# A change to a kernel

A Trainium2 kernel in raw Bass. Each change is traced through the code before it is run; then its result is given, and at the end why.

## The inputs

From the reference program:

~~~python
kernel_name = 'mk_xattn_ffn_d1_seqx_r8_e2d1ea'
~~~

The reference program's inputs, by name, type and shape:

~~~text
x: float32 [4, 256, 128]
ctx_768: float32 [4, 1601, 96]
L0_xattn_Wq: float32 [128, 512]
L0_xattn_Wk: float32 [96, 512]
L0_xattn_Wv: float32 [96, 512]
L0_xattn_Wo: float32 [512, 128]
L0_xattn_bo: float32 [128]
L0_ffn_router_w: float32 [128, 8]
L0_ffn_router_b: float32 [8]
L0_ffn_sw1: float32 [128, 256]
L0_ffn_sb1: float32 [256]
L0_ffn_sw2: float32 [256, 128]
L0_ffn_sb2: float32 [128]
L0_ffn_rw1: float32 [8, 128, 256]
L0_ffn_rb1: float32 [8, 256]
L0_ffn_rw2: float32 [8, 256, 128]
L0_ffn_rb2: float32 [8, 128]
~~~

## The kernel

This version passes the check below. Parts that the changes do not touch are left out, as marked.

~~~python
from contextlib import ExitStack
import concourse.bass as bass
from concourse import mybir
P = 128
WARM = 22
REST_1 = 7
REST_2 = 6
TOP = 2
RING = 3
LAG = 2
LEAD = 2.5
SLOTS = 6
ALU = mybir.AluOpType
ACT = mybir.ActivationFunctionType
F32 = mybir.dt.float32
F32R = mybir.dt.float32r
AX = mybir.AxisListType
LN_EPS = 1e-5
def key_units(chunks):
    return [list(range(c, min(c + 2, chunks))) for c in range(0, chunks, 2)]
PE_US = {"scores": 0.7, "v": 0.7, "values": 0.43, "max": 0.19, "g": 0.71, "shift": 0.44, "sums": 0.43, "y": 1.75,
         "yt": 0.22, "xt": 0.22, "xn": 0.5, "router": 1.35, "wrow": 0.44}
DVE_US = {"max": 0.51, "g": 1.45, "shift": 0.72, "sums": 2.3, "y": 0.5, "yt": 1.8, "norm": 1.6, "xt": 0.95,
          "xn": 1.5, "router": 0.5, "rank": 2.6, "wrow": 0.7, "stats": 1.3, "normal": 1.6}
EXP_US, COPY_US, TILING_US, HOP_US = 1.0, 0.6, 0.2, 0.08
def plan(batches, pairs, chunks, heads_per_pair, tiles, blocks, halves, experts):
    units = key_units(chunks)
    n_units = len(units)
    order = [(b, p) for b in range(batches) for p in range(pairs)]
    tasks = [("g", 0, 0)]
    n_v0 = 0
    late = []
    for n, (b, p) in enumerate(order):
# ... lines 34 to 50 left out
        if n == 0:
            tasks.insert(8, ("m", 1))
            rest = [("v0", c) for c in range(n_v0, chunks)]
            tasks += rest[:2] + [("shift", b, p)] + rest[2:] + [("g",) + order[1]]
            start = len(tasks)
            late = []
        if n + 1 == len(order):
# ... lines 58 to 64 left out
    main, held = [], []
    for n, (b, p) in enumerate(order):
        for u, unit in enumerate(units):
# ... lines 68 to 81 left out
            for ago in (1, 2, 3, 4):
# ... lines 83 to 86 left out
                for x in behind.get((u, ago), []):
                    name = x[1][0] if x[0] == "ring" else x[0]
                    if name == "sums":
                        main.append(("ring", ("sums", qb, qp)))
                    elif qp == pairs - 1 and name in ("y", "yt", "xt"):
                        main.append(("ring", (name, qb)))
                    elif qp == pairs - 1 and name == "norm":
# ... lines 94 to 97 left out
    def event(task):
        return task if task[0] in ("v0", "stats", "normal", "m") else ("ring", task)
# ... lines 100 to 105 left out
    def ready(task):
        return max_end.get(task[1:3], 0.0) if task[0] == "shift" else 0.0
    def put(x):
# ... lines 109 to 114 left out
                act = max(act, pe + HOP_US) + COPY_US
                free.append(act + HOP_US)
                return
        if name in DVE_US:
            dve = max(dve, pe + HOP_US) + DVE_US[name] if x[0] == "ring" else dve + DVE_US[name]
        if x[0] == "ring":
            free.append(dve + HOP_US)
# ... lines 122 to 125 left out
    last = None
    for x in main:
        kind, w = x
# ... lines 129 to 155 left out
                split.add(w[0])
        last = kind
    return out
def plan_experts(experts, chunks, halves, last_pair):
    b = last_pair[0]
    last = halves - 1
    per = (experts + 1) * chunks
    parts = [(None,)] * last + [(0, 1)]
    amid = {0: [("ring", ("sums",) + last_pair)], 2: [("ring", ("y", b))], 5: [("ring", ("xt", b))],
            6: [("ring", ("router", last)), ("exp", last)], 7: [("rank", last), ("best", last)]}
    behind = {2: [("ring", ("yt", b))], 3: [("norm", b)]}
    out, n, waiting, weighted = [], 0, [], []
    for h in range(halves):
        for turn, e in enumerate([experts] + list(range(experts))):
            new = list(range(n, n + chunks))
            out += [("first", i) for i in new]
            if e < experts:
                out.append(("ring", ("spread", h, e)))
            out += [("weigh", i) for i in new if e < experts]
            if h == 0:
                out += amid.get(turn, [])
            out += [("split", i) for i in weighted]
            weighted = new
            waiting.append(new)
            if len(waiting) > LAG:
                out += [("second", (i, part)) for i in waiting.pop(0) for part in parts[i // per]]
            if h == 1 and turn == 0:
                out.append(("ring", ("wrow", last)))
            if h and turn == LAG - 1:
                out.append(("out", (h - 1, None)))
            if h and turn == LAG:
                out.append(("ring", ("back", h - 1, None)))
            if h == 0:
                out += behind.get(turn, [])
            n += chunks
    out += [("split", i) for i in weighted]
    rest = [i for new in waiting for i in new]
    out += [("second", (i, 0)) for i in rest] + [("out", (last, 0))]
    out += [("second", (i, 1)) for i in rest[:-chunks]] + [("ring", ("back", last, 0))]
    out += [("second", (i, 1)) for i in rest[-chunks:]]
    return out + [("out", (last, 1)), ("ring", ("back", last, 1))]
def build(nc, x, ctxT, WqkT, Wv, Wo, bo, router_w, router_b, sw1, sb1, sw2, sb2, rw1, rb1, rw2, rb2, out):
    B, S, D = x.shape
    C, L = ctxT.shape[1:]
    INNER = Wv.shape[1]
    E, _, H = rw1.shape
    DH = 64
    HEADS = INNER // DH
    PAIRS = HEADS // 2
    T = S // P
    NT = B * T
    FULL = L // P
    REST = L - FULL * P
    CH = FULL + 1
    UNITS = key_units(CH)
    NU = len(UNITS)
    ROWC = C
    BLOCKS = 4
    BW = -(-L // BLOCKS)
    BW += BW % 2
    SCALE = float(DH) ** -0.5
    NE = E + 1
    HK = H // P
    HALF = 512
    NHALF = B * S // HALF
    TH = HALF // P
    WLO = 32
# ... lines 223 to 225 left out
    ring_no = {w: k for k, w in enumerate(ring_list)}
    sorts = [[w for w in ring_list if w[0] == name] for name in ("v", "back")]
    sorts.append([w for w in ring_list if w[0] not in ("v", "back", "spread")])
    nth = {w: k for some in sorts for k, w in enumerate(some)}
    def quarter(i):
        return slice(i * BW, min((i + 1) * BW, L))
    def unit_no(b, p, u):
        return (b * PAIRS + p) * NU + u
    with ExitStack() as ctx:
        def sb(name, shape, dt=F32):
            return ctx.enter_context(nc.sbuf_tensor(name, shape, dt))
        def sem(name):
            return ctx.enter_context(nc.semaphore(name))
        ident = sb("ident", [P, P])
        x_sb = sb("x_sb", [P, NT, D])
        x1 = x_sb
        xn = sb("xn", [P, NT, D])
        stats = sb("stats", [P, NT, 6])
        mv = sb("mv", [P, NT, 2])
        veps = sb("veps", [P, NT])
        rstd = sb("rstd", [P, NT])
        neg_half = sb("neg_half", [P, NT])
        xnT_hi = sb("xnT_hi", [P, B * S], F32R)
        xnT_lo = sb("xnT_lo", [P, B * S], F32R)
        raw = sb("raw", [P, NE * HK * D])
# ... lines 251 to 272 left out
        psum_keys = work[:, 0, :].rearrange("p (a b c) -> p a b c", a=2, b=2)
        ones = sb("ones", [P, DH])
        o_raw = sb("o_raw", [P, S])
        oT = work[:, 1, :].rearrange("p (a b c) -> p a b c", a=2, b=PAIRS)
# ... lines 277 to 291 left out
        logit = sb("logit", [P, TH, E])
        neg_lmax = sb("neg_lmax", [P, TH])
        lexp = sb("lexp", [P, TH, E])
        lsum = sb("lsum", [P, TH])
        rsum = sb("rsum", [P, TH])
        rprob = sb("rprob", [P, TH, E + 8])
        top8 = sb("top8", [P, TH, 8])
        low = sb("low", [P, TH, E + 8])
        weight = sb("weight", [P, TH, E])
        wrow = early[:].rearrange("p (t r) -> p t r", t=NT)
        wT = sb("wT", [P, B * S], F32R)
        w_hi = sb("w_hi", [P, TH, E], F32R)
        outT = xn[:].rearrange("p t d -> p (t d)")
        out_sb = x_sb
        HID = (B * PAIRS * NU - (6 if SLOTS == 6 else 4)) % SLOTS
        hid = probs[:, HID:HID + 2].rearrange("p a b c -> p (a b) c")
        HIDW = (HID + 2) % SLOTS
# ... lines 309 to 311 left out
        SPLITS = hid_hi.shape[1]
        def w2_lo(e):
            per = L // (HK * D)
            t = (ctxT_hi_all, ctxT_lo_all)[e // per]
            return t[:, B % 2, e % per * HK * D:(e % per + 1) * HK * D].rearrange("p (k d) -> p k d", k=HK)
        ps = ctx.enter_context(nc.psum_tensor("ps", [P, 8, 512], F32))
        def s_bank(n, c):
            return ps[:, 2 * (n % 2) + c, :]
        def ring(k):
            return ps[:, 4 + k % RING, :]
        o_bank = ps[:, 4 + RING, 0:S]
        HB = 3
        def out_bank(h, part):
            return ps[:, 3, :] if part is None else ps[:, (4 + RING, 3)[part], 0:S]
        def tokens(h, part):
            return slice(h * HALF, (h + 1) * HALF) if part is None else slice(h * HALF + part * S, h * HALF + part * S + S)
        ctx_hi_ready, ctx_lo_ready = sem("ctx_hi_ready"), sem("ctx_lo_ready")
        wv_hi_ready, w2_hi_ready = sem("wv_hi_ready"), sem("w2_hi_ready")
        g_hi_ready, rden_ready, ranked = sem("g_hi_ready"), sem("rden_ready"), sem("ranked")
        wrow_zero = sem("wrow_zero")
# ... lines 332 to 340 left out
        rstd_ready = sem("rstd_ready")
        var_ready = sem("var_ready")
        dve_done = sem("dve_done")
        setup_filled = sem("setup_filled")
        setup_taken = sem("setup_taken")
        xn_ready = sem("xn_ready")
        s_bias_turned = sem("bias_turned")
        ring_filled = sem("ring_filled")
        ring_taken = sem("ring_taken")
        max_ready = sem("max_ready")
        scores_ready = sem("scores_ready")
        probs_ready = sem("probs_ready")
        values_done = sem("values_done")
        summed = sem("summed")
        o_raw_ready = sem("o_raw_ready")
        v0_filled, v0_taken = sem("v0_filled"), sem("v0_taken")
        first_ready = sem("first_ready")
        logit_ready, lexp_ready, w_ready = sem("logit_ready"), sem("lexp_ready"), sem("w_ready")
# ... lines 359 to 361 left out
        w2_done = sem("w2_done")
        outT_taken = sem("outT_taken")
        acc_done, out_ready, s_out = sem("acc_done"), sem("out_ready"), sem("stored")
        def taken(w):
            if w[0] == "v":
                return v_taken, nth[w] + 1
            if w[0] == "back":
                return out_ready, nth[w] + 1
            if w[0] == "spread":
                return hidw_ready, weighed[items.index((w[1], w[2], HK - 1))]
            return ring_taken, nth[w] + 1
        def activations(n):
            return hid[:, n % 4, :] if items[n][1] == E else hid_w[:, n % 8, :]
        def m_parts(i):
            bank, n = ((0, 1), (2, PAIRS - 1))[i]
            hi, lo = (m.rearrange("p (a two) c -> p two a c", two=2)[:, :, i:i + n, :] for m in (m_hi, m_lo))
            return hi, lo, ps[:, bank:bank + 2, 0:n * C].rearrange("p two (a c) -> p two a c", a=n)
        block = ctx.enter_context(nc.Block())
        items = [(h, e, k) for h in range(NHALF) for e in [E] + list(range(E)) for k in range(HK)]
        NI = len(items)
        LAST_LO = NI - HK
        weighed, count = {}, 0
        for n, (h, e, k) in enumerate(items):
            count += e < E
            weighed[n] = count
        LAST_UNIT = B * PAIRS * NU
        LAST_PAIR = (B - 1, PAIRS - 1)
        HID_UNITS = LAST_UNIT - 4 if SLOTS == 6 else LAST_UNIT - 2
        HID_SUMS = (B * PAIRS - 1) * (NU - 1) + HID_UNITS - (LAST_UNIT - NU) - 1
        assert HID + 2 <= SLOTS and HIDW + 4 <= SLOTS and (HID_UNITS - 1) % SLOTS == HID + 1
        def add_probabilities(ops, engine, then_own, w):
            b, p, u, _ = w
            n, pair = unit_no(b, p, u), b * PAIRS + p
            acc = psum_keys[:, pair % 2]
            if u == 0:
                return
            engine.wait_ge(summed, pair * (NU - 1) + u - 1)
            engine.wait_ge(probs_ready, n + 1)
            pr = probs[:, n % SLOTS]
            if u == 1:
                if pair >= 2:
                    engine.wait_ge(ring_filled, ring_no[("sums",) + divmod(pair - 2, PAIRS)] + 1)
                ops.tensor_tensor(acc, probs[:, (n - 1) % SLOTS], pr, ALU.add).then_inc(summed, 1)
            elif u < NU - 1:
                ops.tensor_tensor(acc, acc, pr, ALU.add).then_inc(summed, 1)
            else:
                then_own(ops.tensor_tensor(acc[:, 0], acc[:, 0], acc[:, 1], ALU.add))
                ops.tensor_tensor(acc[0:REST, 0], acc[0:REST, 0], pr[0:REST, 0], ALU.add).then_inc(summed, 1)
        @block.sync
        def _(sp):
            xv = x_sb[:].rearrange("p (b j) d -> p b (j d)", j=T)
            xd = x.rearrange("b (p j) d -> p b (j d)", j=T)
            def load_ctx(b):
                if b:
                    sp.wait_ge(ctx_lo_ready, BLOCKS * b)
                for i in range(1 if b else BLOCKS):
                    cs = slice(0, L) if b else quarter(i)
                    sp.dma_start(ctx_raw[:, cs], ctxT[b][:, cs]).then_inc(s_ctx[b] if b else s_ctx0[i], 16)
# ... lines 420 to 455 left out
        def _(pool):
            g = nc.gpsimd
            done = [0]
            def own(ins):
                done[0] += 1
                ins.then_inc(pool_done, 1)
            def then_own(ins):
                own(ins)
                pool.wait_ge(pool_done, done[0])
            def inverse_roots(tiles, round_no):
                pool.wait_ge(var_ready, round_no)
                g.tensor_tensor(rstd[:, tiles], veps[:, tiles], neg_half[:, tiles], ALU.pow).then_inc(rstd_ready, 1)
            own(g.memset(ones[:], 1.0))
            own(g.memset(neg_half[:], -0.5))
            then_own(g.memset(ident[:], 0.0))
# ... lines 471 to 475 left out
            def low_part(b, i):
                pool.wait_ge(ctx_hi_ready, BLOCKS * b + i + 1)
                cs = quarter(i)
                g.tensor_tensor(ctxT_lo[:, b % 2, cs], ctx_raw[:, cs], ctxT_hi[0:C, b % 2, cs].bitcast(F32),
                                ALU.subtract).then_inc(ctx_lo_ready, 1)
            low_part(0, 0)
            pool.wait_ge(s_wv, 16)
# ... lines 483 to 497 left out
            then_own(g.tensor_copy(rw_hi[:], rw_sb[:]))
            g.tensor_tensor(w1_lo[:], w1_sb, w1_hi[:].bitcast(F32), ALU.subtract).then_inc(w_split, 1)
            g.tensor_tensor(rw_lo[:], rw_sb[:], rw_hi[:].bitcast(F32), ALU.subtract).then_inc(w_split, 1)
            pool.wait_ge(setup_filled, 3)
            g.memset(wrow, 0.0).then_inc(wrow_zero, 1)
            pool.wait_ge(wrow_zero, 1)
            g.memset(wrow[:, :, E:E + 1], 1.0).then_inc(wrow_zero, 1)
            pool.wait_ge(w_split, 3)
            pool.wait_ge(wrow_zero, 2)
            for kind, w in steps:
                if kind == "ctx":
                    low_part(*w)
                if kind == "best":
                    pool.wait_ge(ranked, w + 1)
                    then_own(g.tensor_tensor(weight[:], rprob[:, :, 0:E], low[:, :, 0:E], ALU.subtract))
                    then_own(g.tensor_copy(w_hi[:], weight[:]))
                    hi = w_hi[:].bitcast(F32)
                    wr = wrow[:, w * TH:(w + 1) * TH, :]
                    g.tensor_copy(wr[:, :, 0:E], hi)
                    g.tensor_tensor(wr[:, :, WLO:WLO + E], weight[:], hi, ALU.subtract).then_inc(w_ready, 1)
                if kind == "w2":
                    pool.wait_ge(w2_hi_ready, w + 1)
# ... lines 520 to 525 left out
                if kind == "split":
# ... lines 527 to 531 left out
                    g.tensor_tensor(hid_lo[:, w % SPLITS, :], activations(w), hid_hi[:, w % SPLITS, :].bitcast(F32),
                                    ALU.subtract).then_inc(hid_lo_ready, 1)
                if kind == "scores" and w[3] == 0 and w[:2] != LAST_PAIR:
                    add_probabilities(g, pool, then_own, w)
        @block.scalar
        def _(act):
            def high_part(b, i):
                act.wait_ge(s_ctx[b] if b else s_ctx0[i], 16)
                if b >= 2:
                    act.wait_ge(scores_ready, unit_no(b - 1, 0, 0))
                cs = quarter(i)
                nc.scalar.copy(ctxT_hi[0:C, b % 2, cs], ctx_raw[:, cs]).then_inc(ctx_hi_ready, 1)
            act.wait_ge(setup_filled, 1)
            hi, _, src = m_parts(0)
            nc.scalar.copy(hi, src).then_inc(first_ready, 1)
            act.wait_ge(setup_filled, 2)
            nc.scalar.copy(xnT_hi[:, 0:S], ps[:, 7, 0:S]).then_inc(first_ready, 1)
            for i in range(BLOCKS):
                high_part(0, i)
# ... lines 551 to 553 left out
            for kind, w in steps:
                if kind == "m":
                    act.wait_ge(setup_filled, 3)
                    hi, _, src = m_parts(1)
                    nc.scalar.copy(hi, src).then_inc(first_ready, 1)
                elif kind == "ctx":
                    high_part(*w)
                elif kind == "ring" and w[0] == "v":
                    b, c = w[1:]
                    rows = P if c < FULL else REST
                    act.wait_ge(ring_filled, ring_no[w] + 1)
                    act.wait_ge(values_done, unit_no(b - 1, PAIRS - 1, c // 2) + 1)
                    nc.scalar.copy(v_sb[0:rows, c, :], ring(ring_no[w])[0:rows, :]).then_inc(v_taken, 1)
                elif kind == "w2":
                    if w == 0:
# ... lines 569 to 571 left out
                elif kind == "v0":
                    rows = P if w < FULL else REST
                    act.wait_ge(v0_filled, w + 1)
                    nc.scalar.copy(v_sb[0:rows, w, :], ps[0:rows, w % 2, :]).then_inc(v0_taken, 1)
                elif kind == "scores" and w[3] == len(UNITS[w[2]]) - 1:
                    n, u = unit_no(*w[:3]), w[2]
# ... lines 578 to 580 left out
                    if n >= SLOTS:
                        act.wait_ge(values_done, n - SLOTS + 1)
                        pair, uu = (n - SLOTS) // NU, (n - SLOTS) % NU
                        act.wait_ge(summed, pair * (NU - 1) + max(uu, 1))
                    wide = len(UNITS[u])
                    rows = P if wide == 2 else REST
                    s = ps[0:rows, 2 * (n % 2):2 * (n % 2) + wide, :]
                    nc.scalar.activation(probs[0:rows, n % SLOTS, 0:wide, :], s, ACT.Exp,
                                         scale=SCALE).then_inc(probs_ready, 1)
                elif kind == "take":
                    pair = w[0] * PAIRS + w[1]
                    act.wait_ge(values_done, NU * (pair + 1))
                    if pair:
                        act.wait_ge(*taken(("sums",) + divmod(pair - 1, PAIRS)))
                    nc.scalar.copy(o_raw[:], o_bank).then_inc(o_raw_ready, 1)
                elif kind == "exp":
                    act.wait_ge(logit_ready, w + 1)
                    for t in range(TH):
                        ins = nc.scalar.activation(lexp[:, t, :], logit[:, t, :], ACT.Exp,
                                                   bias=neg_lmax[:, t:t + 1])
                    ins.then_inc(lexp_ready, 1)
                elif kind == "split":
                    n = w
                    if n == 0:
# ... lines 605 to 628 left out
        def _(dve):
            v = nc.vector
            count = [0]
            def then_own(ins):
                count[0] += 1
                ins.then_inc(dve_done, 1)
                dve.wait_ge(dve_done, count[0])
            def halves(hi, lo, src, signal):
                then_own(v.tensor_copy(hi, src))
                v.tensor_tensor(lo, src, hi.bitcast(F32), ALU.subtract).then_inc(signal, 1)
            def moments(src, tiles):
                for t in tiles:
                    ins = v.bn_stats(stats[:, t, :], src[:, t, :])
                then_own(ins)
                for t in tiles:
                    ins = v.bn_aggr(mv[:, t, :], stats[:, t, :])
                then_own(ins)
                ts = slice(tiles[0], tiles[-1] + 1)
                v.tensor_scalar(veps[:, ts], mv[:, ts, 1], LN_EPS, None, ALU.add).then_inc(var_ready, 1)
            def normal(src, tiles, round_no):
                dve.wait_ge(rstd_ready, round_no)
                for t in tiles:
                    ins = v.tensor_scalar(xn[:, t, :], src[:, t, :], mv[:, t, 0:1], rstd[:, t:t + 1],
                                          ALU.subtract, ALU.mult)
                ins.then_inc(xn_ready, 1)
            dve.wait_ge(s_x0, 16)
            moments(x_sb, range(T))
            normal(x_sb, range(T), 1)
            dve.wait_ge(first_ready, 1)
            hi, lo, src = m_parts(0)
            v.tensor_tensor(lo, src, hi.bitcast(F32), ALU.subtract).then_inc(setup_taken, 1)
            dve.wait_ge(first_ready, 2)
            v.tensor_tensor(xnT_lo[:, 0:S], ps[:, 7, 0:S], xnT_hi[:, 0:S].bitcast(F32), ALU.subtract
                            ).then_inc(setup_taken, 1)
            for kind, w in steps:
                if kind == "m":
                    dve.wait_ge(first_ready, 3)
                    hi, lo, src = m_parts(1)
                    v.tensor_tensor(lo, src, hi.bitcast(F32), ALU.subtract).then_inc(setup_taken, 1)
                if kind == "scores" and w[:2] == LAST_PAIR and w[3] == len(UNITS[w[2]]) - 1:
                    add_probabilities(v, dve, then_own, w)
                if kind == "ring" and w[0] != "v":
                    k = ring_no[w]
                    src = ring(k)
                    dve.wait_ge(ring_filled, k + 1)
                    b = w[1]
                    if w[0] == "xn":
# ... lines 676 to 689 left out
                    elif w[0] == "max":
                        _, b, p, i, t, blk = w
                        v.tensor_reduce(maxes[:, p % 2, i * T + t, blk:blk + 1], src[:, 0:BW], AX.X,
                                        ALU.max).then_inc(ring_taken, 1)
                        if (i, t, blk) == (1, T - 1, BLOCKS - 1):
                            dve.wait_ge(*taken(w))
                            v.tensor_reduce(neg_max[:, p % 2, :, C], maxes[:, p % 2, :, :], AX.X, ALU.max,
                                            negate=True).then_inc(max_ready, 1)
                    elif w[0] == "shift":
                        p = w[2]
                        v.tensor_copy(g_hi[C:C + 1, b % 2, 2 * p:2 * p + 2, :],
                                      src[C:C + 1, :].rearrange("p (h s) -> p h s", h=2)).then_inc(ring_taken, 1)
                    elif w[0] == "sums":
                        pair = b * PAIRS + w[2]
                        rden = src[:, 0:S]
                        v.reciprocal(rden, rden).then_inc(rden_ready, 1)
                        dve.wait_ge(rden_ready, pair + 1)
                        dve.wait_ge(o_raw_ready, pair + 1)
                        v.tensor_tensor(oT[:, b % 2, w[2], :], o_raw[:], rden, ALU.mult).then_inc(ring_taken, 1)
                    elif w[0] == "y":
                        v.tensor_scalar(yT[:], src[:, 0:S], biasT[:, NE * HK:NE * HK + 1], None,
                                        ALU.add).then_inc(ring_taken, 1)
                    elif w[0] == "yt":
                        tiles = range(b * T, (b + 1) * T)
                        v.tensor_tensor(x1[:, b * T:(b + 1) * T, :], src[:, 0:T * D].rearrange("p (t d) -> p t d", t=T),
                                        x_sb[:, b * T:(b + 1) * T, :], ALU.add).then_inc(ring_taken, 1)
                        dve.wait_ge(*taken(w))
                        moments(x1, tiles)
                    elif w[0] == "xt":
                        halves(xnT_hi[:, b * S:(b + 1) * S], xnT_lo[:, b * S:(b + 1) * S], src[:, 0:S], ring_taken)
                    elif w[0] == "router":
                        if b == 0:
                            dve.wait_ge(s_rw, 32)
                        v.tensor_tensor(logit[:], src[:, 0:TH * E].rearrange("p (t e) -> p t e", e=E),
                                        rb_sb[:].unsqueeze(1).to_broadcast([P, TH, E]), ALU.add).then_inc(ring_taken, 1)
                        dve.wait_ge(*taken(w))
                        v.tensor_reduce(neg_lmax[:], logit[:], AX.X, ALU.max, negate=True).then_inc(logit_ready, 1)
                    elif w[0] == "back":
                        t = tokens(*w[1:])
                        t0, t1 = t.start // P, t.stop // P
                        v.tensor_tensor(out_sb[:, t0:t1, :], src[:, 0:(t1 - t0) * P].rearrange("p (t d) -> p t d", d=D),
                                        x1[:, t0:t1, :], ALU.add).then_inc(out_ready, 1)
                    elif w[0] == "wrow":
                        v.tensor_copy(wT[:, b * HALF:(b + 1) * HALF], src).then_inc(ring_taken, 1)
                elif kind == "norm":
                    normal(x1, range(w * T, (w + 1) * T), B + w + 1)
                elif kind == "rank":
                    dve.wait_ge(lexp_ready, w + 1)
                    then_own(v.tensor_reduce(lsum[:], lexp[:], AX.X, ALU.add))
                    then_own(v.reciprocal(rsum[:], lsum[:]))
                    if w == 0:
                        dve.wait_ge(consts_ready, 4)
                    else:
                        dve.wait_ge(w_ready, w)
                    then_own(v.tensor_tensor(rprob[:, :, 0:E], lexp[:], rsum[:].unsqueeze(2).to_broadcast([P, TH, E]),
                                             ALU.mult))
# ... lines 746 to 749 left out
                    for t in range(TH):
                        ins = v.match_replace(low[:, t, 0:E + 8 - TOP], top8[:, t, :], rprob[:, t, 0:E + 8 - TOP], 0.0)
                    ins.then_inc(ranked, 1)
                elif kind == "stats":
                    dve.wait_ge(s_x, 16)
                    moments(x_sb, range(w * T, w * T + T))
                elif kind == "normal":
                    normal(x_sb, range(w * T, w * T + T), w + 1)
                elif kind == "weigh":
                    n, (h, e, k) = w, items[w]
                    dve.wait_ge(hid_ready, n + 1)
                    dve.wait_ge(ring_filled, ring_no[("spread", h, e)] + 1)
                    if weighed[n] == 1:
                        dve.wait_ge(values_done, LAST_UNIT)
                        dve.wait_ge(summed, B * PAIRS * (NU - 1))
                    if n >= 8:
                        dve.wait_ge(hid_lo_ready, n - 7)
                    v.tensor_tensor(hid_w[:, n % 8, :], ring(ring_no[("spread", h, e)]), hid[:, n % 4, :],
                                    ALU.mult).then_inc(hidw_ready, 1)
                elif kind == "split":
                    n = w
# ... lines 771 to 785 left out
        def _(pe):
            mm, turn = nc.tensor.matmul, nc.tensor.transpose
            idr = ident[:]
            def three(dst, a_hi, a_lo, b_hi, b_lo, start=True, stop=True):
                mm(dst, a_hi, b_hi, start=start, stop=False)
                mm(dst, a_hi, b_lo, start=False, stop=False)
                return mm(dst, a_lo, b_hi, start=False, stop=stop)
            def keep_awake(n):
                for _ in range(n):
                    mm(ps[0:DH, 4, 0:DH], ones[:], ones[:], start=True, stop=True)
            pe.wait_ge(pool_done, 1)
            keep_awake(WARM)
            def product_of_weights(i):
                for p in ((0,), range(1, PAIRS))[i]:
                    for r in range(2):
                        rows, j = slice(DH * r, DH * r + DH), p - i
                        ins = mm(ps[:, 2 * i + r, j * C:(j + 1) * C], wqT[rows, p, :], wkT[rows, p, :],
                                 start=True, stop=True)
                ins.then_inc(setup_filled, 1)
            pe.wait_ge(s_wqk, 16)
            product_of_weights(0)
            pe.wait_ge(consts_ready, 1)
            pe.wait_ge(xn_ready, 1)
            for t in range(T):
                ins = turn(ps[:, 7, t * P:(t + 1) * P], xn[:, t, :], idr)
            ins.then_inc(setup_filled, 1)
            keep_awake(REST_1)
            def ring_free(k):
                if k >= RING:
                    pe.wait_ge(*taken(ring_list[k - RING]))
            for kind, w in steps:
                if kind == "ring":
                    k = ring_no[w]
                    dst = ring(k)
                    b = w[1]
                    ring_free(k)
                    if w[0] == "xn":
                        pe.wait_ge(xn_ready, 3 + b)
                        t0 = T + 4 * b
                        t1 = min(t0 + 4, NT)
                        for t in range(t0, t1):
# ... lines 827 to 831 left out
                    elif w[0] == "g":
                        if b == 0:
                            pe.wait_ge(setup_taken, 3 if w[2] else 2)
                        if b and w[2] == 0:
                            pe.wait_ge(*taken(("xn", 1)))
                        for i in range(2):
                            h = 2 * w[2] + i
# ... lines 839 to 857 left out
                        for j in range(2 * T):
                            ins = turn(dst[0:C + 1, j * P:(j + 1) * P], neg_max[:, p % 2, j, :], idr)
                    elif w[0] == "sums":
                        pair = b * PAIRS + w[2]
                        pe.wait_ge(summed, (pair + 1) * (NU - 1))
                        for i in range(2):
                            ins = mm(dst[DH * i:DH * (i + 1), 0:S], ones[:, :],
                                     psum_keys[:, pair % 2, 0, i * S:(i + 1) * S], start=True, stop=True)
                    elif w[0] == "y":
                        pe.wait_ge(*taken(("sums", b, PAIRS - 1)))
                        pe.wait_ge(s_wo, 16)
                        for c in range(PAIRS):
                            ins = mm(dst[:, 0:S], wo_sb[:, c, :], oT[:, b % 2, c, :], start=(c == 0),
                                     stop=(c == PAIRS - 1))
                    elif w[0] == "yt":
                        pe.wait_ge(*taken(("y", b)))
                        for t in range(T):
                            ins = turn(dst[:, t * D:(t + 1) * D], yT[:, t * P:(t + 1) * P], idr)
                    elif w[0] == "xt":
                        pe.wait_ge(xn_ready, B + b + 1)
                        for t in range(T):
                            ins = turn(dst[:, t * P:(t + 1) * P], xn[:, b * T + t, :], idr)
                    elif w[0] == "router":
                        pe.wait_ge(w_split, 3)
                        pe.wait_ge(*taken(("xt", (b + 1) * B // NHALF - 1)))
                        for t in range(TH):
                            q = slice((b * TH + t) * P, (b * TH + t + 1) * P)
                            ins = three(dst[:, t * E:(t + 1) * E], xnT_hi[:, q], xnT_lo[:, q], rw_hi[:], rw_lo[:])
                    elif w[0] == "wrow":
                        pe.wait_ge(w_ready, b + 1)
                        for t in range(TH):
                            ins = turn(dst[:, t * P:(t + 1) * P], wrow[:, b * TH + t, :], idr)
# ... lines 890 to 907 left out
                elif kind == "scores":
# ... lines 909 to 914 left out
                    if j == 0:
                        if u == 0 and p == 0:
                            pe.wait_ge(ctx_lo_ready, BLOCKS * (b + 1))
                        pe.wait_ge(*taken(("shift", b, p)))
                        if n >= 2:
                            pe.wait_ge(probs_ready, n - 1)
                    rows = P if c < FULL else REST
                    ks = slice(c * P, c * P + rows)
                    dst = s_bank(n, j)[0:rows, :]
                    gh = g_hi[:, b % 2, 2 * p:2 * p + 2, :].rearrange("p h s -> p (h s)")
# ... lines 925 to 930 left out
                elif kind == "values":
                    b, p, u, j = w
                    n, pair, c = unit_no(b, p, u), b * PAIRS + p, UNITS[u][j]
                    if j == 0:
                        pe.wait_ge(probs_ready, n + 1)
                        if u == 0 and pair:
                            pe.wait_ge(o_raw_ready, pair)
                    rows = P if c < FULL else REST
                    if p == 0 and b:
                        pe.wait_ge(*taken(("v", b, c)))
                    for i in range(2):
                        h = 2 * p + i
# ... lines 943 to 991 left out
_INS = ["x", "ctx_T", "WqkT", "L0_xattn_Wv", "L0_xattn_Wo", "L0_xattn_bo",
        "L0_ffn_router_w", "L0_ffn_router_b", "L0_ffn_sw1", "L0_ffn_sb1", "L0_ffn_sw2", "L0_ffn_sb2",
        "L0_ffn_rw1", "L0_ffn_rb1", "L0_ffn_rw2", "L0_ffn_rb2"]
def kernel(**inputs):
# ... lines 996 to 1006 left out
    for name in _INS:
        a = _np.ascontiguousarray(given[name])
        arrays[f"in_{name}_dram"] = a
        args.append(nc.dram_tensor(f"in_{name}_dram", a.shape, _mybir.dt.from_np(a.dtype), kind="ExternalInput").ap())
    shape = inputs["x"].shape
    out = nc.dram_tensor("out_0_dram", shape, _mybir.dt.from_np(_np.dtype("float32")), kind="ExternalOutput").ap()
# ... lines 1013 to 1016 left out
~~~

## The check

Each version is built for the chip and then run in the instruction-level simulator with its race detector on. The run must end, and the outputs must be finite and agree with the reference within bounds. A version can fail by a data race, a semaphore race, a deadlock, NaN or inf, wrong values, a read of memory that it has not written, or a refusal by the build. The simulator fills memory that was never written with NaN and refuses most reads of bytes that still belong to an earlier tile.

## Change 1, to the kernel above

~~~diff
--- before.py
+++ after.py
@@ -20,8 +20,8 @@
     return [list(range(c, min(c + 2, chunks))) for c in range(0, chunks, 2)]
 PE_US = {"scores": 0.7, "v": 0.7, "values": 0.43, "max": 0.19, "g": 0.71, "shift": 0.44, "sums": 0.43, "y": 1.75,
          "yt": 0.22, "xt": 0.22, "xn": 0.5, "router": 1.35, "wrow": 0.44}
-DVE_US = {"max": 0.51, "g": 1.45, "shift": 0.72, "sums": 2.3, "y": 0.5, "yt": 1.8, "norm": 1.6, "xt": 0.95,
-          "xn": 1.5, "router": 0.5, "rank": 2.6, "wrow": 0.7, "stats": 1.3, "normal": 1.6}
+DVE_US = {"max": 0.51, "g": 1.45, "shift": 0.72, "sums": 2.3, "y": 0.5, "yt": 1.8, "xt": 0.95,
+          "xn": 1.5, "router": 0.5, "rank": 2.6, "wrow": 0.7, "stats": 1.3}
 EXP_US, COPY_US, TILING_US, HOP_US = 1.0, 0.6, 0.2, 0.08
 def plan(batches, pairs, chunks, heads_per_pair, tiles, blocks, halves, experts):
     units = key_units(chunks)
@@ -51,7 +51,7 @@
         if n == 0:
             tasks.insert(8, ("m", 1))
             rest = [("v0", c) for c in range(n_v0, chunks)]
-            tasks += rest[:2] + [("shift", b, p)] + rest[2:] + [("g",) + order[1]]
+            tasks += rest[:2] + [("shift", b, p)] + rest[2:-2] + [("g",) + order[1]] + rest[-2:]
             start = len(tasks)
             late = []
         if n + 1 == len(order):
@@ -87,7 +87,7 @@
                 for x in behind.get((u, ago), []):
                     name = x[1][0] if x[0] == "ring" else x[0]
                     if name == "sums":
-                        main.append(("ring", ("sums", qb, qp)))
+                        main.append(("ring", ("sums", qb, qp)) if (b, p) == order[-1] else ("sums", (qb, qp)))
                     elif qp == pairs - 1 and name in ("y", "yt", "xt"):
                         main.append(("ring", (name, qb)))
                     elif qp == pairs - 1 and name == "norm":
@@ -115,6 +115,10 @@
                 act = max(act, pe + HOP_US) + COPY_US
                 free.append(act + HOP_US)
                 return
+        if name == "sums" and x[0] != "ring":
+            pe += PE_US[name]
+            dve = max(dve, pe + HOP_US) + DVE_US[name]
+            return
         if name in DVE_US:
             dve = max(dve, pe + HOP_US) + DVE_US[name] if x[0] == "ring" else dve + DVE_US[name]
         if x[0] == "ring":
@@ -156,6 +160,8 @@
                 split.add(w[0])
         last = kind
     return out
+def expert_order(half, experts):
+    return [experts] + list(range(experts)) if half == 0 else list(range(experts)) + [experts]
 def plan_experts(experts, chunks, halves, last_pair):
     b = last_pair[0]
     last = halves - 1
@@ -166,9 +172,11 @@
     behind = {2: [("ring", ("yt", b))], 3: [("norm", b)]}
     out, n, waiting, weighted = [], 0, [], []
     for h in range(halves):
-        for turn, e in enumerate([experts] + list(range(experts))):
+        for turn, e in enumerate(expert_order(h, experts)):
             new = list(range(n, n + chunks))
             out += [("first", i) for i in new]
+            if h == 1 and turn == 0:
+                out.append(("ring", ("wrow", last)))
             if e < experts:
                 out.append(("ring", ("spread", h, e)))
             out += [("weigh", i) for i in new if e < experts]
@@ -179,8 +187,6 @@
             waiting.append(new)
             if len(waiting) > LAG:
                 out += [("second", (i, part)) for i in waiting.pop(0) for part in parts[i // per]]
-            if h == 1 and turn == 0:
-                out.append(("ring", ("wrow", last)))
             if h and turn == LAG - 1:
                 out.append(("out", (h - 1, None)))
             if h and turn == LAG:
@@ -244,6 +250,8 @@
         mv = sb("mv", [P, NT, 2])
         veps = sb("veps", [P, NT])
         rstd = sb("rstd", [P, NT])
+        shift = sb("shift", [P, NT])
+        neg_mean = sb("neg_mean", [P, NT])
         neg_half = sb("neg_half", [P, NT])
         xnT_hi = sb("xnT_hi", [P, B * S], F32R)
         xnT_lo = sb("xnT_lo", [P, B * S], F32R)
@@ -320,6 +328,8 @@
         def ring(k):
             return ps[:, 4 + k % RING, :]
         o_bank = ps[:, 4 + RING, 0:S]
+        def sums_bank(pair):
+            return s_bank((pair + 2) * NU - 1, 1)[:, 0:S]
         HB = 3
         def out_bank(h, part):
             return ps[:, 3, :] if part is None else ps[:, (4 + RING, 3)[part], 0:S]
@@ -343,10 +353,11 @@
         dve_done = sem("dve_done")
         setup_filled = sem("setup_filled")
         setup_taken = sem("setup_taken")
-        xn_ready = sem("xn_ready")
+        xn0_ready, xn_ready = sem("xn0_ready"), sem("xn_ready")
         s_bias_turned = sem("bias_turned")
         ring_filled = sem("ring_filled")
         ring_taken = sem("ring_taken")
+        sums_filled, sums_taken = sem("sums_filled"), sem("sums_taken")
         max_ready = sem("max_ready")
         scores_ready = sem("scores_ready")
         probs_ready = sem("probs_ready")
@@ -362,6 +373,10 @@
         w2_done = sem("w2_done")
         outT_taken = sem("outT_taken")
         acc_done, out_ready, s_out = sem("acc_done"), sem("out_ready"), sem("stored")
+        LAST_SUMS = B * PAIRS - 2
+        def sums_done(pair):
+            w = ("sums",) + divmod(pair, PAIRS)
+            return (sums_taken, pair + 1) if pair < LAST_SUMS else taken(w)
         def taken(w):
             if w[0] == "v":
                 return v_taken, nth[w] + 1
@@ -377,9 +392,9 @@
             hi, lo = (m.rearrange("p (a two) c -> p two a c", two=2)[:, :, i:i + n, :] for m in (m_hi, m_lo))
             return hi, lo, ps[:, bank:bank + 2, 0:n * C].rearrange("p two (a c) -> p two a c", a=n)
         block = ctx.enter_context(nc.Block())
-        items = [(h, e, k) for h in range(NHALF) for e in [E] + list(range(E)) for k in range(HK)]
+        items = [(h, e, k) for h in range(NHALF) for e in expert_order(h, E) for k in range(HK)]
         NI = len(items)
-        LAST_LO = NI - HK
+        LAST_LO = NI - 2 * HK
         weighed, count = {}, 0
         for n, (h, e, k) in enumerate(items):
             count += e < E
@@ -400,7 +415,7 @@
             pr = probs[:, n % SLOTS]
             if u == 1:
                 if pair >= 2:
-                    engine.wait_ge(ring_filled, ring_no[("sums",) + divmod(pair - 2, PAIRS)] + 1)
+                    engine.wait_ge(sums_filled, pair - 1)
                 ops.tensor_tensor(acc, probs[:, (n - 1) % SLOTS], pr, ALU.add).then_inc(summed, 1)
             elif u < NU - 1:
                 ops.tensor_tensor(acc, acc, pr, ALU.add).then_inc(summed, 1)
@@ -464,7 +479,11 @@
                 pool.wait_ge(pool_done, done[0])
             def inverse_roots(tiles, round_no):
                 pool.wait_ge(var_ready, round_no)
-                g.tensor_tensor(rstd[:, tiles], veps[:, tiles], neg_half[:, tiles], ALU.pow).then_inc(rstd_ready, 1)
+                if round_no == 1:
+                    g.tensor_tensor(rstd[:, tiles], veps[:, tiles], neg_half[:, tiles], ALU.pow).then_inc(rstd_ready, 1)
+                    return
+                then_own(g.tensor_tensor(rstd[:, tiles], veps[:, tiles], neg_half[:, tiles], ALU.pow))
+                g.tensor_tensor(shift[:, tiles], neg_mean[:, tiles], rstd[:, tiles], ALU.mult).then_inc(rstd_ready, 1)
             own(g.memset(ones[:], 1.0))
             own(g.memset(neg_half[:], -0.5))
             then_own(g.memset(ident[:], 0.0))
@@ -507,7 +526,7 @@
             for kind, w in steps:
                 if kind == "ctx":
                     low_part(*w)
-                if kind == "best":
+                if kind == "best" and w < NHALF - 1:
                     pool.wait_ge(ranked, w + 1)
                     then_own(g.tensor_tensor(weight[:], rprob[:, :, 0:E], low[:, :, 0:E], ALU.subtract))
                     then_own(g.tensor_copy(w_hi[:], weight[:]))
@@ -541,6 +560,12 @@
                     act.wait_ge(scores_ready, unit_no(b - 1, 0, 0))
                 cs = quarter(i)
                 nc.scalar.copy(ctxT_hi[0:C, b % 2, cs], ctx_raw[:, cs]).then_inc(ctx_hi_ready, 1)
+            def normal(src, tiles, round_no):
+                act.wait_ge(rstd_ready, round_no)
+                for t in tiles:
+                    ins = nc.scalar.activation(xn[:, t, :], src[:, t, :], ACT.Identity, bias=shift[:, t:t + 1],
+                                               scale=rstd[:, t:t + 1])
+                ins.then_inc(xn_ready, 1)
             act.wait_ge(setup_filled, 1)
             hi, _, src = m_parts(0)
             nc.scalar.copy(hi, src).then_inc(first_ready, 1)
@@ -558,6 +583,12 @@
                     nc.scalar.copy(hi, src).then_inc(first_ready, 1)
                 elif kind == "ctx":
                     high_part(*w)
+                elif kind == "normal":
+                    normal(x_sb, range(w * T, w * T + T), w + 1)
+                elif kind == "norm":
+                    if w == 0:
+                        act.wait_ge(*taken(("xn", 1)))
+                    normal(x1, range(w * T, (w + 1) * T), B + w + 1)
                 elif kind == "ring" and w[0] == "v":
                     b, c = w[1:]
                     rows = P if c < FULL else REST
@@ -591,14 +622,11 @@
                     pair = w[0] * PAIRS + w[1]
                     act.wait_ge(values_done, NU * (pair + 1))
                     if pair:
-                        act.wait_ge(*taken(("sums",) + divmod(pair - 1, PAIRS)))
+                        act.wait_ge(*sums_done(pair - 1))
                     nc.scalar.copy(o_raw[:], o_bank).then_inc(o_raw_ready, 1)
                 elif kind == "exp":
                     act.wait_ge(logit_ready, w + 1)
-                    for t in range(TH):
-                        ins = nc.scalar.activation(lexp[:, t, :], logit[:, t, :], ACT.Exp,
-                                                   bias=neg_lmax[:, t:t + 1])
-                    ins.then_inc(lexp_ready, 1)
+                    nc.scalar.activation(lexp[:], logit[:], ACT.Exp).then_inc(lexp_ready, 1)
                 elif kind == "split":
                     n = w
                     if n == 0:
@@ -644,16 +672,21 @@
                     ins = v.bn_aggr(mv[:, t, :], stats[:, t, :])
                 then_own(ins)
                 ts = slice(tiles[0], tiles[-1] + 1)
+                v.tensor_scalar(neg_mean[:, ts], mv[:, ts, 0], -1.0, None, ALU.mult)
                 v.tensor_scalar(veps[:, ts], mv[:, ts, 1], LN_EPS, None, ALU.add).then_inc(var_ready, 1)
-            def normal(src, tiles, round_no):
-                dve.wait_ge(rstd_ready, round_no)
-                for t in tiles:
-                    ins = v.tensor_scalar(xn[:, t, :], src[:, t, :], mv[:, t, 0:1], rstd[:, t:t + 1],
-                                          ALU.subtract, ALU.mult)
-                ins.then_inc(xn_ready, 1)
+            def quotient(b, p, rden, signal):
+                pair = b * PAIRS + p
+                v.reciprocal(rden, rden).then_inc(rden_ready, 1)
+                dve.wait_ge(rden_ready, pair + 1)
+                dve.wait_ge(o_raw_ready, pair + 1)
+                v.tensor_tensor(oT[:, b % 2, p, :], o_raw[:], rden, ALU.mult).then_inc(signal, 1)
             dve.wait_ge(s_x0, 16)
             moments(x_sb, range(T))
-            normal(x_sb, range(T), 1)
+            dve.wait_ge(rstd_ready, 1)
+            for t in range(T):
+                ins = v.tensor_scalar(xn[:, t, :], x_sb[:, t, :], mv[:, t, 0:1], rstd[:, t:t + 1],
+                                      ALU.subtract, ALU.mult)
+            ins.then_inc(xn0_ready, 1)
             dve.wait_ge(first_ready, 1)
             hi, lo, src = m_parts(0)
             v.tensor_tensor(lo, src, hi.bitcast(F32), ALU.subtract).then_inc(setup_taken, 1)
@@ -667,6 +700,9 @@
                     v.tensor_tensor(lo, src, hi.bitcast(F32), ALU.subtract).then_inc(setup_taken, 1)
                 if kind == "scores" and w[:2] == LAST_PAIR and w[3] == len(UNITS[w[2]]) - 1:
                     add_probabilities(v, dve, then_own, w)
+                if kind == "sums":
+                    dve.wait_ge(sums_filled, w[0] * PAIRS + w[1] + 1)
+                    quotient(*w, sums_bank(w[0] * PAIRS + w[1]), sums_taken)
                 if kind == "ring" and w[0] != "v":
                     k = ring_no[w]
                     src = ring(k)
@@ -700,12 +736,7 @@
                         v.tensor_copy(g_hi[C:C + 1, b % 2, 2 * p:2 * p + 2, :],
                                       src[C:C + 1, :].rearrange("p (h s) -> p h s", h=2)).then_inc(ring_taken, 1)
                     elif w[0] == "sums":
-                        pair = b * PAIRS + w[2]
-                        rden = src[:, 0:S]
-                        v.reciprocal(rden, rden).then_inc(rden_ready, 1)
-                        dve.wait_ge(rden_ready, pair + 1)
-                        dve.wait_ge(o_raw_ready, pair + 1)
-                        v.tensor_tensor(oT[:, b % 2, w[2], :], o_raw[:], rden, ALU.mult).then_inc(ring_taken, 1)
+                        quotient(w[1], w[2], src[:, 0:S], ring_taken)
                     elif w[0] == "y":
                         v.tensor_scalar(yT[:], src[:, 0:S], biasT[:, NE * HK:NE * HK + 1], None,
                                         ALU.add).then_inc(ring_taken, 1)
@@ -723,7 +754,9 @@
                         v.tensor_tensor(logit[:], src[:, 0:TH * E].rearrange("p (t e) -> p t e", e=E),
                                         rb_sb[:].unsqueeze(1).to_broadcast([P, TH, E]), ALU.add).then_inc(ring_taken, 1)
                         dve.wait_ge(*taken(w))
-                        v.tensor_reduce(neg_lmax[:], logit[:], AX.X, ALU.max, negate=True).then_inc(logit_ready, 1)
+                        then_own(v.tensor_reduce(neg_lmax[:], logit[:], AX.X, ALU.max, negate=True))
+                        v.tensor_tensor(logit[:], logit[:], neg_lmax[:].unsqueeze(2).to_broadcast([P, TH, E]), ALU.add
+                                        ).then_inc(logit_ready, 1)
                     elif w[0] == "back":
                         t = tokens(*w[1:])
                         t0, t1 = t.start // P, t.stop // P
@@ -731,8 +764,6 @@
                                         x1[:, t0:t1, :], ALU.add).then_inc(out_ready, 1)
                     elif w[0] == "wrow":
                         v.tensor_copy(wT[:, b * HALF:(b + 1) * HALF], src).then_inc(ring_taken, 1)
-                elif kind == "norm":
-                    normal(x1, range(w * T, (w + 1) * T), B + w + 1)
                 elif kind == "rank":
                     dve.wait_ge(lexp_ready, w + 1)
                     then_own(v.tensor_reduce(lsum[:], lexp[:], AX.X, ALU.add))
@@ -750,11 +781,18 @@
                     for t in range(TH):
                         ins = v.match_replace(low[:, t, 0:E + 8 - TOP], top8[:, t, :], rprob[:, t, 0:E + 8 - TOP], 0.0)
                     ins.then_inc(ranked, 1)
+                elif kind == "best" and w == NHALF - 1:
+                    dve.wait_ge(ranked, w + 1)
+                    dve.wait_ge(wrow_zero, 2)
+                    then_own(v.tensor_tensor(weight[:], rprob[:, :, 0:E], low[:, :, 0:E], ALU.subtract))
+                    then_own(v.tensor_copy(w_hi[:], weight[:]))
+                    hi = w_hi[:].bitcast(F32)
+                    wr = wrow[:, w * TH:(w + 1) * TH, :]
+                    v.tensor_copy(wr[:, :, 0:E], hi)
+                    v.tensor_tensor(wr[:, :, WLO:WLO + E], weight[:], hi, ALU.subtract).then_inc(w_ready, 1)
                 elif kind == "stats":
                     dve.wait_ge(s_x, 16)
                     moments(x_sb, range(w * T, w * T + T))
-                elif kind == "normal":
-                    normal(x_sb, range(w * T, w * T + T), w + 1)
                 elif kind == "weigh":
                     n, (h, e, k) = w, items[w]
                     dve.wait_ge(hid_ready, n + 1)
@@ -805,7 +843,7 @@
             pe.wait_ge(s_wqk, 16)
             product_of_weights(0)
             pe.wait_ge(consts_ready, 1)
-            pe.wait_ge(xn_ready, 1)
+            pe.wait_ge(xn0_ready, 1)
             for t in range(T):
                 ins = turn(ps[:, 7, t * P:(t + 1) * P], xn[:, t, :], idr)
             ins.then_inc(setup_filled, 1)
@@ -813,14 +851,25 @@
             def ring_free(k):
                 if k >= RING:
                     pe.wait_ge(*taken(ring_list[k - RING]))
+            def row_sums(b, p, dst):
+                pair = b * PAIRS + p
+                pe.wait_ge(summed, (pair + 1) * (NU - 1))
+                for i in range(2):
+                    ins = mm(dst[DH * i:DH * (i + 1), :], ones[:, :],
+                             psum_keys[:, pair % 2, 0, i * S:(i + 1) * S], start=True, stop=True)
+                return ins
             for kind, w in steps:
+                if kind == "sums":
+                    pair = w[0] * PAIRS + w[1]
+                    pe.wait_ge(probs_ready, (pair + 2) * NU - 2)
+                    row_sums(*w, sums_bank(pair)).then_inc(sums_filled, 1)
                 if kind == "ring":
                     k = ring_no[w]
                     dst = ring(k)
                     b = w[1]
                     ring_free(k)
                     if w[0] == "xn":
-                        pe.wait_ge(xn_ready, 3 + b)
+                        pe.wait_ge(xn_ready, 2 + b)
                         t0 = T + 4 * b
                         t1 = min(t0 + 4, NT)
                         for t in range(t0, t1):
@@ -858,13 +907,9 @@
                         for j in range(2 * T):
                             ins = turn(dst[0:C + 1, j * P:(j + 1) * P], neg_max[:, p % 2, j, :], idr)
                     elif w[0] == "sums":
-                        pair = b * PAIRS + w[2]
-                        pe.wait_ge(summed, (pair + 1) * (NU - 1))
-                        for i in range(2):
-                            ins = mm(dst[DH * i:DH * (i + 1), 0:S], ones[:, :],
-                                     psum_keys[:, pair % 2, 0, i * S:(i + 1) * S], start=True, stop=True)
+                        ins = row_sums(w[1], w[2], dst[:, 0:S])
                     elif w[0] == "y":
-                        pe.wait_ge(*taken(("sums", b, PAIRS - 1)))
+                        pe.wait_ge(*sums_done(b * PAIRS + PAIRS - 1))
                         pe.wait_ge(s_wo, 16)
                         for c in range(PAIRS):
                             ins = mm(dst[:, 0:S], wo_sb[:, c, :], oT[:, b % 2, c, :], start=(c == 0),
@@ -874,7 +919,7 @@
                         for t in range(T):
                             ins = turn(dst[:, t * D:(t + 1) * D], yT[:, t * P:(t + 1) * P], idr)
                     elif w[0] == "xt":
-                        pe.wait_ge(xn_ready, B + b + 1)
+                        pe.wait_ge(xn_ready, B + b)
                         for t in range(T):
                             ins = turn(dst[:, t * P:(t + 1) * P], xn[:, b * T + t, :], idr)
                     elif w[0] == "router":
@@ -918,6 +963,8 @@
                         pe.wait_ge(*taken(("shift", b, p)))
                         if n >= 2:
                             pe.wait_ge(probs_ready, n - 1)
+                    if u == 1 and j == 1 and n > 2 * NU:
+                        pe.wait_ge(sums_taken, min(b * PAIRS + p - 1, LAST_SUMS))
                     rows = P if c < FULL else REST
                     ks = slice(c * P, c * P + rows)
                     dst = s_bank(n, j)[0:rows, :]
~~~

### Trace

Step 1, inventory.
- `DVE_US` drops `norm` and `normal`. `tasks` moves `g` of pair 1 ahead of the last two `v0`.
- `main` emits non-ring `("sums", ...)` except during the last pair; `put` models it.
- `expert_order` puts the shared expert last in half 1. `wrow` moves ahead of `spread`.
- New SBUF `shift` and `neg_mean`, 4·NT bytes each per partition.
- `sums_bank` borrows PSUM bank 1 or 3. New semaphores `xn0_ready`, `sums_filled`, `sums_taken`; new `sums_done`.
- `items` and `LAST_LO` change; the `acc` guard now uses `sums_filled`.
- Pool computes `shift`; ACT takes over `normal`; the exp becomes one instruction.
- DVE computes `neg_mean`, `quotient`, the subtraction in `logit`, and the last `best`.
- PE gets `row_sums`, shifted `xn_ready` counts, and a `sums_taken` wait in scores.

Step 2, which sums go where. Let N = B·PAIRS. The non-ring branch runs unless `(b, p) == order[-1]`. With sums one pair behind, pairs 0..N-3 use the new path; N-2 and N-1 use the ring. `LAST_SUMS = N-2` and `pair < LAST_SUMS` make the same division. `behind`, which sets the lag, is left out; the division is confirmed only for lag 1.

Step 3, the borrowed bank. Sums of pair 0 use `s_bank(2*NU-1, 1)`: the second bank of the last unit of pair 1. Does that unit use it? `add_probabilities` for u = NU-1 reads only `pr[0:REST, 0]`, so the last unit has one chunk, and the exp reads `wide` = 1 bank. The earlier holder is unit n-2 = 2·NU-3. Its exp makes `probs_ready` 2·NU-2, exactly the PE wait `(pair + 2) * NU - 2`. Earlier readers are closed off.

Step 4, the next holder is n+2 = 2·NU+1: pair 2, u = 1, j = 1. There `n > 2 * NU` holds and PE waits `sums_taken >= 1`. A middle pair q waits q-1, meaning pair q-2 is consumed. The last pair N-1 waits N-2, the final total. Pair 1 has NU+1 and needs no wait. `quotient` increments `sums_taken` on its multiply, after the reciprocal has finished by `rden_ready`, so the whole use of the bank is covered.

Step 5, can the PE wait in sums block on later scores? It needs the exp of unit NU-3 of the following pair. The printed code does not show where sums falls among the units. If it stood before those scores, PE would hang; this remains an unseen condition, with no failure established.

Step 6, accumulator and output. For pair 2, `sums_filled >= 1` means pair 0's matmuls have read `psum_keys[:, 0]`; the last pair waits N-2. The total never needs to exceed N-2. `take` of pair q waits `sums_done(q-1)` before replacing `o_raw`, with the ring count for q = N-1. `y` of an earlier batch ends at a pair below N-2 if PAIRS ≥ 2, and the last batch uses the ring. These counts close.

Step 7, normalisation counts. The first tiles now increment `xn0_ready` from DVE; all `xn_ready` increments come from ACT, so no mixed producers remain. Take B = 4, T = 2 as an example of the printed formulas: setup gives three increments. `xn` 0 needs batches 1 and 2, count 2; `xn` 1 needs count 3. These are `2 + b`. `norm` of b gives B+b, matching the `xt` wait. `rstd_ready` keeps its old count because only the second Pool operation of each later round increments it.

Step 8, bytes for ACT. `neg_mean` follows `then_own` on `bn_aggr`, so `mv` is complete. Its write has no increment, but `veps` follows on the same engine and carries `var_ready`. The Trainium skill's VectorE page describes the next operation as held until the pipe empties, while warning that DRAIN is not a data fence. Is `neg_mean` visible at `var_ready`? The PSUM page gives a strict FIFO queue for VectorE, and the increment fires at completion of the later instruction. `neg_mean` is a shorter or equal operation ahead of it, and its reader, Pool, waits `var_ready`. A small doubt remains, no demonstrated inversion.
Pool waits for its `rstd` before writing `shift`; ACT waits `rstd_ready`. `func(scale*x+bias)` gives x·rstd - mean·rstd, with legal [P,1] operands.

Step 9, xn overwrite. `norm` 0 first waits `taken(("xn", 1))`, reached after all initial transposes; later `norm` steps follow on ACT. `x1` was completed before `moments`, so its read is ordered through `var_ready` and `rstd_ready`. Round 1 still has DVE reading `mv` and `rstd`; a later Pool rewrite depends on a later DVE `var_ready`.

Step 10, ACT waiting for Pool. Pool may stop in `add_probabilities` at j = 0 for an exp ACT issues at j = 1. If `norm` stood between those steps and Pool's matching `inverse_roots` came after the add, they would wait on each other. The placement and the Pool calls are left out. The cycle cannot be asserted.

Step 11, router. The maximum is finished by `then_own` before `logit` is changed in place; `logit_ready` follows the addition. One exp over the shifted values equals the former biased exps. `rank` waits `lexp_ready` before the next router can rewrite.

Step 12, last `best`. With NHALF = 2, Pool's half 0 result raises `w_ready` to 1. DVE `rank` 1 waits for it before DVE `best` rewrites `weight` and `w_hi`. DVE's increment is therefore second; it cannot stand in for Pool's. `ranked` covers `low`, `wrow_zero >= 2` covers the clears, and both split writes wait for `w_hi`. PE's wrow wait is 2.

Step 13, expert order. `plan_experts` and `items` call the same `expert_order`; `spread` indexes `items`. Half 1 now needs routed weights at turn 0, and `wrow` precedes the first `spread`. `hid_w` reuse retains `hid_lo_ready >= n-7`. `LAST_LO` now starts at expert E-1, still the last routed expert; its uses are left out. The moved `v0` tasks keep their relative order; their PE waits are left out too.

Step 14, forecast. No printed access leads to a certain failure. The riskiest is the PE write of `sums_bank`, closed before it by `probs_ready` and after it by `sums_taken` at u = 1, j = 1. Unseen placement leaves a hang as the chief alternative. A pass is expected.

Verdict before the run: it passes the check (chance of passing: 77 in 100).

### Result

The version passed the check. It also gave the right result on a Trainium2 chip.

## Why change 1 passed

A near version deadlocked:

~~~text
DeadlockException: Deadlock detected!
simulate(): machine quiescent with 24 timeline(s) still parked — deadlock:
  Core 0: PE waits for DVE, DVE waits for PE.
  Core 0: PE is stuck at I-3174 (Matmult, kernel.py:987): sums_taken (Sem142) is 0 and must be >= 1. DVE I-1741 (TensorTensor, kernel.py:681) would add 1, but comes 2 instructions after I-1738, where DVE is stuck; 13 more instructions would add to it.
  Core 0: DVE is stuck at I-1738 (Reciprocal, kernel.py:678): sums_filled (Sem141) is 0 and must be >= 1. PE I-3192 (Matmult, kernel.py:857) would add 1, but comes 15 instructions after I-3174, where PE is stuck; 13 more instructions would add to it.
[cut]
~~~

From that version to this one (the hunks that bear on the fault; one other is left out):

~~~diff
--- before.py
+++ after.py
@@ -329,5 +329,6 @@
             return ps[:, 4 + k % RING, :]
         o_bank = ps[:, 4 + RING, 0:S]
-        sums_bank = ps[:, 4 + RING, S:2 * S]
+        def sums_bank(pair):
+            return s_bank((pair + 2) * NU - 1, 1)[:, 0:S]
         HB = 3
         def out_bank(h, part):
@@ -702,5 +703,5 @@
                 if kind == "sums":
                     dve.wait_ge(sums_filled, w[0] * PAIRS + w[1] + 1)
-                    quotient(*w, sums_bank, sums_taken)
+                    quotient(*w, sums_bank(w[0] * PAIRS + w[1]), sums_taken)
                 if kind == "ring" and w[0] != "v":
                     k = ring_no[w]
@@ -851,14 +852,16 @@
                 if k >= RING:
                     pe.wait_ge(*taken(ring_list[k - RING]))
-            def row_sums(b, p, dst, first):
+            def row_sums(b, p, dst):
                 pair = b * PAIRS + p
                 pe.wait_ge(summed, (pair + 1) * (NU - 1))
                 for i in range(2):
                     ins = mm(dst[DH * i:DH * (i + 1), :], ones[:, :],
-                             psum_keys[:, pair % 2, 0, i * S:(i + 1) * S], start=first, stop=True)
+                             psum_keys[:, pair % 2, 0, i * S:(i + 1) * S], start=True, stop=True)
                 return ins
             for kind, w in steps:
                 if kind == "sums":
-                    row_sums(*w, sums_bank, False).then_inc(sums_filled, 1)
+                    pair = w[0] * PAIRS + w[1]
+                    pe.wait_ge(probs_ready, (pair + 2) * NU - 2)
+                    row_sums(*w, sums_bank(pair)).then_inc(sums_filled, 1)
                 if kind == "ring":
                     k = ring_no[w]
@@ -961,4 +964,6 @@
                         if n >= 2:
                             pe.wait_ge(probs_ready, n - 1)
+                    if u == 1 and j == 1 and n > 2 * NU:
+                        pe.wait_ge(sums_taken, min(b * PAIRS + p - 1, LAST_SUMS))
                     rows = P if c < FULL else REST
                     ks = slice(c * P, c * P + rows)
@@ -978,6 +983,4 @@
                         if u == 0 and pair:
                             pe.wait_ge(o_raw_ready, pair)
-                        elif pair:
-                            pe.wait_ge(sums_taken, min(pair, LAST_SUMS))
                     rows = P if c < FULL else REST
                     if p == 0 and b:
~~~

The place most easily broken is the PE's own order around a borrowed PSUM bank: a wait for DVE to consume the row sums must come after the PE instruction that produces them.

The near version kept the sums in `ps[:, 4 + RING, S:2 * S]`, beside `o_bank`. Its values branch ran `pe.wait_ge(sums_taken, min(pair, LAST_SUMS))`. The message shows PE I-3174 needing `sums_taken` 1. DVE would add it after I-1738, which needs `sums_filled` 1. PE I-3192 supplies that, 15 instructions behind I-3174. Line 987 of the message lies in the values branch: the last hunk puts the removed wait at line 981, six lines above it. A value of 1 there is `min(pair, LAST_SUMS)` for pair 1.

Now `sums_bank(pair)` takes the bank that the last, one-chunk unit of the next pair leaves unused. `pe.wait_ge(probs_ready, (pair + 2) * NU - 2)` covers its last reader, unit 2·NU-3 for pair 0. The next writer is unit 2·NU+1, in pair 2, where `if u == 1 and j == 1 and n > 2 * NU:` waits for `sums_taken` 1. Pair 1 has no such wait, so pair 0's sums can be issued first.

The deciding rule, from code and message: an in-order PE cannot wait for a result of its own later instruction.

The trace in hindsight. The forecast was right. Steps 3 and 4 decided it: unit 2·NU-3 gives `probs_ready` 2·NU-2, and the next holder 2·NU+1 waits for one consumed sum. The message's one plus 13 further increments make 14; with step 2's lag of one pair that is N-2 = `LAST_SUMS`, which gives B·PAIRS = 16. The message alone does not prove the lag. The check settles step 5's conditional hang over `sums` placement, step 10's possible cycle between ACT and Pool, and step 13's unprinted `LAST_LO` and `v0` uses, all of which rested on left-out lines. Step 8's doubt over `neg_mean`, which carries no increment of its own, brought no failure in the simulator; the one correct chip run shows no harm but is not proof for every timing.

To carry over. When a result moves to a borrowed PSUM bank, find the bank's last reader and next writer, and check that each wait for the result's consumer stands after the producing instruction on the same engine's queue.
